# A change to a kernel

A Trainium2 kernel in raw Bass. Each change is traced through the code before it is run; then its result is given, and at the end why.

## The inputs

From the reference program:

~~~python
kernel_name = 'mk_gnn_preln_d4_gnn_r32_d1a783'
~~~

The reference program's inputs, by name, type and shape:

~~~text
x: float32 [3125, 64]
src: int32 [53125]
dst: int32 [53125]
edge_attr_32: float32 [53125, 32]
edge_type_3: int32 [53125]
edge_weight: float32 [53125]
edge_weight1: float32 [53125, 1]
L0_gnn_weight: float32 [3, 64, 64]
L0_gnn_w_ih: float32 [192, 64]
L0_gnn_w_hh: float32 [192, 64]
L0_gnn_b_ih: float32 [192]
L0_gnn_b_hh: float32 [192]
L0_gnn_gamma: float32 [64]
L0_gnn_beta: float32 [64]
L1_gnn_W1p: float32 [128, 64]
L1_gnn_b1p: float32 [128]
L1_gnn_W1n: float32 [128, 64]
L1_gnn_b1n: float32 [128]
L1_gnn_W2p: float32 [64, 128]
L1_gnn_b2p: float32 [64]
L1_gnn_W2n: float32 [64, 128]
L1_gnn_b2n: float32 [64]
L2_gnn_w1: float32 [2, 64, 64]
L2_gnn_root1: float32 [64, 64]
L2_gnn_b1: float32 [64]
L2_gnn_w2: float32 [2, 64, 64]
L2_gnn_root2: float32 [64, 64]
L2_gnn_b2: float32 [64]
L3_gnn_W1: float32 [5, 64, 128]
L3_gnn_b1: float32 [5, 128]
L3_gnn_W2: float32 [5, 128, 64]
L3_gnn_b2: float32 [5, 64]
L3_gnn_We1: float32 [5, 32, 64]
L3_gnn_be1: float32 [5, 64]
L3_gnn_We2: float32 [5, 64, 64]
L3_gnn_be2: float32 [5, 64]
L3_gnn_res_w: float32 [5]
L3_gnn_dot_scale: float32 [5]
L3_gnn_ln_g: float32 [5, 64]
L3_gnn_ln_b: float32 [5, 64]
~~~

## The kernel

This version passes the check below. Parts that the changes do not touch are left out, as marked.

~~~python
import concourse.bass as bass
from concourse import mybir
from contextlib import ExitStack
F32 = mybir.dt.float32
I32 = mybir.dt.int32
BF16 = mybir.dt.bfloat16
F16 = mybir.dt.float16
ALU = mybir.AluOpType
ACT = mybir.ActivationFunctionType
AX = mybir.AxisListType.X
N, D, E, ED, L3L, REL = 3125, 64, 53125, 32, 5, 3
TP, TB = 125, 25
# ... lines 13 to 23 left out
PARTS = 3
# ... lines 25 to 31 left out
def gnn_kernel(nc, a, out):
    ctx = ExitStack()
    with ctx:
# ... lines 35 to 68 left out
        x = sb("x", [TP, TB, D])
        h = sb("h", [TP, TB, D])
        y = sb("y", [TP, TB, D])
        wide = sb("wide", [TP, TB, 2 * D])
        hid_t = sb("hid_t", [128, TB * 128])
# ... lines 74 to 79 left out
        raw_f = hid_t[0:G, 0:5 * GE].rearrange("p (k i) -> p k i", i=GE)
        h_t = sb("h_t", [D + 1, TB, TP])
# ... lines 82 to 84 left out
        deg = sb("deg", [TP, TB, 3])
        ndinv = sb("ndinv", [TP, TB])
        mean = sb("mean", [TP, TB])
        nbias = sb("nbias", [TP, TB])
        var = sb("var", [TP, TB])
        scratch = wide[:, :, :].rearrange("p b c -> p (b c)")
# ... lines 91 to 93 left out
        stats = sb("stats", [TP, TB, 6])
        parts_n = TB * PARTS * D
        parts = [sb("parts", [TP, TB, PARTS * D], BF16)[:, :, :],
                 acc2_all[0:TP, 0:parts_n // 2].bitcast(BF16).rearrange("p (b c) -> p b c", b=TB)]
        src_hot = [t.bitcast(BF16).rearrange("p (b c) -> p b c", b=TB) for t in (scratch[:, :], hid_t[0:TP, :])]
        src_bc = sb("src_bc", [128, 2, 2 * 128], F16)
        node_i = sb("node_i", [TP, TB], I32)
        node_no = sb("node_no", [TP, TB, 128], F16)
# ... lines 102 to 135 left out
        dve_done, act_done, pe_step, ps_read, pool_done = (
            sem("dve_done"), sem("act_done"), sem("pe_step"), sem("ps_read"), sem("pool_done"))
# ... lines 138 to 142 left out
        stored, h_ready, var_ready, std_ready = sem("stored"), sem("h_ready"), sem("var_ready"), sem("std_ready")
        swh_sum, swh_ready, deg_turned, deg_read = (
            sem("swh_sum"), sem("swh_ready"), sem("deg_turned"), sem("deg_read"))
        gates_done, rz_ready, pre_ready, cand_ready, hnew_ready, hnew_turned, ht_ready = (
            sem("gates_done"), sem("rz_ready"), sem("pre_ready"), sem("cand_ready"),
            sem("hnew_ready"), sem("hnew_turned"), sem("ht_ready"))
# ... lines 149 to 164 left out
        def linked(eng, done):
            count = [0]
            def link(ins):
                count[0] += 1
                ins.then_inc(done, 1)
                eng.wait_ge(done, count[0])
            return link
        def by_tile(t):
            return t.rearrange("c (p b) -> c b p", b=TB)
        def row_bc(ap2, width):
            return ap2.unsqueeze(2).to_broadcast([ap2.shape[0], ap2.shape[1], width])
        def const_bc(ap1):
            return ap1.unsqueeze(1).to_broadcast([ap1.shape[0], TB, ap1.shape[1]])
        def bcast_rows(ap1, parts):
            return ap1.unsqueeze(0).to_broadcast([parts, ap1.shape[0]])
        N_CLEAR = 10
        with nc.Block() as block:
            @block.gpsimd
            def _(pool):
# ... lines 184 to 189 left out
                nc.gpsimd.iota(node_i[:], pattern=[[1, TB]], base=-MID, channel_multiplier=TB).then_inc(pool_done, 1)
# ... lines 191 to 198 left out
            def _(v):
                for t in (dstrel, src_f, type_f, weight, h_t, y, spline_w, first_row, w1pn):
                    nc.vector.memset(t[:], 0.0).then_inc(dve_done, 1)
                nc.vector.memset(epsc[:], LN_EPS).then_inc(dve_done, 1)
                v.wait_ge(dve_done, 10)
                nc.vector.memset(h_t[D:D + 1, :, :], 1.0).then_inc(dve_done, 1)
                v.wait_ge(pool_done, 5)
                nc.vector.tensor_copy(iota0[:], iota_i[:]).then_inc(dve_done, 1)
                nc.vector.tensor_copy(node_no[:], row_bc(node_i[:], 128)).then_inc(dve_done, 1)
                nc.vector.memset(src_bc[:], 0.0).then_inc(dve_done, 1)
                v.wait_ge(dve_done, 14)
            @block.sync
            def _(sp):
# ... lines 212 to 214 left out
                for k, name in enumerate(("src", "dst", "edge_type_3")):
# ... lines 216 to 219 left out
                sp.dma_start(raw_i[G - 1:G, 1, tail:GE], a["dst"][E - (GE - tail):E].unsqueeze(0)).then_inc(loads, 16)
# ... lines 221 to 225 left out
                sp.dma_start(x[:], a["x"].rearrange("(p b) c -> p b c", b=TB)).then_inc(loads, 16)
# ... lines 227 to 293 left out
        rejoin()
        HALF = 13
        def node_stats(v, link, src):
            for b in range(TB):
                s = nc.vector.bn_stats(stats[:, b, :], src[:, b, :])
            link(s)
            gap = nbias
            link(nc.vector.tensor_tensor(gap[:], stats[:, :, 1], stats[:, :, 4], op=ALU.subtract))
            link(nc.vector.tensor_tensor(gap[:], gap[:], gap[:], op=ALU.mult))
            link(nc.vector.tensor_tensor(var[:], stats[:, :, 2], stats[:, :, 5], op=ALU.add))
            link(nc.vector.tensor_scalar(var[:], var[:], 1.0 / D, None, ALU.mult))
            nc.vector.scalar_tensor_tensor(var[:], gap[:], 0.25, var[:], ALU.mult, ALU.add).then_inc(var_ready, 1)
            link(nc.vector.tensor_tensor(mean[:], stats[:, :, 1], stats[:, :, 4], op=ALU.add))
            link(nc.vector.tensor_scalar(mean[:], mean[:], 0.5, None, ALU.mult))
            v.wait_ge(std_ready, 1)
            link(nc.vector.reciprocal(var[:], var[:]))
            nc.vector.scalar_tensor_tensor(nbias[:], mean[:], -1.0, var[:], ALU.mult, ALU.mult).then_inc(norm_ready, 1)
        def norm_tiles_dve(v, link, src, dst):
            for b in range(HALF):
                s = nc.vector.tensor_scalar(dst[:, b, :], src[:, b, :], mean[:, b:b + 1], var[:, b:b + 1],
                                            ALU.subtract, ALU.mult)
            link(s)
        def norm_tiles_act(act, src, dst, func, done):
            act.wait_ge(var_ready, 1)
            nc.scalar.activation(var[:], var[:], ACT.Sqrt, bias=epsc[0:TP, :]).then_inc(std_ready, 1)
            act.wait_ge(norm_ready, 1)
            for b in range(HALF, TB):
                s = nc.scalar.activation(dst[:, b, :], src[:, b, :], func, bias=nbias[:, b:b + 1],
                                         scale=var[:, b:b + 1])
            s.then_inc(done, 1)
        def layer_norm_relu(v, link, src, dst, done):
            node_stats(v, link, src)
            norm_tiles_dve(v, link, src, dst)
            nc.vector.tensor_scalar(dst[:, 0:HALF, :], dst[:, 0:HALF, :], 0.0, None, ALU.max).then_inc(done, 1)
        def make_parts(v, link, rows, left, out_parts):
            for k in range(PARTS):
                part = out_parts[..., k * D:(k + 1) * D]
# ... lines 331 to 336 stand in the diff
            nc.vector.tensor_copy(win_row[:], first_row[:]).then_inc(windows_set, 1)
        table_h = table[0:N, :].rearrange("(p b) c -> p b c", b=TB)
        table_n = table[N:2 * N, :].rearrange("(p b) c -> p b c", b=TB)
        def flat(ap):
            return ap.rearrange("p a b -> p (a b)")
        def node_cols(ap, b):
            return ap[:, b:b + TB * (TP - 1) + 1:TB]
        with nc.Block() as block:
            @block.vector
            def _(v):
                link = linked(v, dve_done)
                link(nc.vector.tensor_copy(flat(raw_f[:, 0:3, :]), flat(raw_i)))
                link(nc.vector.tensor_reduce(first[:, 0:1], raw_f[:, 1, :], AX, ALU.min))
                link(nc.vector.tensor_reduce(last[:], raw_f[:, 1, :], AX, ALU.max))
                link(nc.vector.tensor_tensor(first[:, 1:2], last[:], first[:, 0:1], op=ALU.subtract))
                nc.vector.tensor_scalar(raw_f[:, 1, :], raw_f[:, 1, :], first[:, 0:1], None,
                                        ALU.subtract).then_inc(targets_local, 1)
                for k, dst in ((0, src_f), (1, dstrel), (2, type_f), (3, weight)):
                    v.wait_ge(pe_step, k + 1)
                    nc.vector.tensor_copy(dst[:, 0:G, :],
                                          ps[:, k, 0:EJ * G].rearrange("p (j g) -> p g j", j=EJ)).then_inc(ps_read, 1)
                v.wait_ge(pe_step, 5)
                nc.vector.tensor_copy(spline_w[:, 0:G, :, 1],
                                      ps[:, 4, 0:EJ * G].rearrange("p (j g) -> p g j", j=EJ)).then_inc(ps_read, 1)
                v.wait_ge(pe_step, 6)
                nc.vector.tensor_copy(first_row[:, 0:G], ps[0:1, 5, 0:G]).then_inc(ps_read, 1)
                nc.vector.tensor_copy(span_row[:], ps[0:1, 5, 128:128 + G]).then_inc(ps_read, 1)
                v.wait_ge(ps_read, 7)
                nc.vector.tensor_scalar(spline_w[:, :, :, 0], spline_w[:, :, :, 1], -1.0, 1.0, ALU.mult, ALU.add)
                for r in range(REL):
                    nc.vector.scalar_tensor_tensor(rel_w[:, :, :, r], type_f[:], float(r), weight[:],
                                                   ALU.is_equal, ALU.mult)
                for t in (sign_w, deg_w):
                    nc.vector.tensor_scalar(t[:, :, :, 0], weight[:], 0.0, None, ALU.max)
                    nc.vector.tensor_scalar(t[:, :, :, 1], weight[:], -1.0, 0.0, ALU.mult, ALU.max)
                nc.vector.memset(deg_w[:, :, :, 2], 1.0)
                link(nc.vector.tensor_copy(src_i[:], src_f[:]))
                link(nc.vector.tensor_scalar(type_f[:], weight[:], 0.0, float(N), ALU.is_lt, ALU.mult))
                link(nc.vector.tensor_tensor(srcsign_i[:], type_f[:], src_f[:], op=ALU.add))
                link(nc.vector.tensor_reduce(span_row[:, 0:1], span_row[:], AX, ALU.max))
                link(nc.vector.tensor_copy(span[:, 0:1], span_row[:, 0:1]))
                link(nc.vector.tensor_scalar(span[:, 0:1], span[:, 0:1], WIN.bit_length() - 1, None,
                                             ALU.logical_shift_right))
                link(nc.vector.tensor_scalar(span[:, 0:1], span[:, 0:1], 1.0, None, ALU.add))
                w3 = raw_f[:, 3, :].rearrange("g (p j) -> g j p", j=EJ)[:, EJ - 1, :]
                s3 = raw_f[:, 0, :].rearrange("g (p j) -> g j p", j=EJ)[:, EJ - 1, :]
                link(nc.vector.tensor_scalar(rows16[:, 0, :], s3, float(-MID), None, ALU.add))
                for k, op in ((1, ALU.is_lt), (2, ALU.is_ge)):
                    link(nc.vector.tensor_scalar(sign16[:], w3, 0.0, NEVER, op, ALU.mult))
# ... lines 386 to 399 stand in the diff
                nc.gpsimd.affine_select(out=raw_f[:, 1, :], in_=raw_f[:, 1, :], compare_op=ALU.is_ge, fill=FAR,
                                        base=E - 1, pattern=[[-1, GE]], channel_multiplier=-GE).then_inc(pool_done, 1)
                pool.wait_ge(pool_done, 1)
            @block.tensor
            def _(pe):
                for m in (0, 1):
                    for g in range(3):
                        t = nc.tensor.transpose(ps[0:D, 6, (3 * m + g) * D:(3 * m + g + 1) * D],
                                                gru_nat[:, m, g, :], ident[0:D, 0:D])
                t.then_inc(weights_turned, 1)
                for k in range(2):
                    nc.tensor.transpose(ps[0:D, 7, k * 128:(k + 1) * 128], w1_nat[:, k, :], ident[:, :])
                for k in range(2):
                    t = nc.tensor.transpose(ps[:, 7, 256 + k * D:256 + (k + 1) * D], w2_nat[:, k, :], ident[0:D, 0:D])
                t.then_inc(weights_turned, 1)
                pe.wait_ge(targets_local, 1)
                for k in range(5):
                    if k == 1:
                        pe.wait_ge(pool_done, 1)
                    for j in range(EJ):
                        t = nc.tensor.transpose(ps[:, k, j * G:(j + 1) * G],
                                                raw_f[:, k, :].rearrange("g (p j) -> g j p", j=EJ)[:, j, :],
                                                ident[0:G, 0:G])
                    t.then_inc(pe_step, 1)
                for k in range(2):
                    t = nc.tensor.transpose(ps[0:1, 5, k * 128:k * 128 + G], first[:, k:k + 1], ident[0:G, 0:G])
                t.then_inc(pe_step, 1)
                pe.wait_ge(act_done, 5)
                for r in range(REL):
                    t = nc.tensor.transpose(ps[0:D, 6, r * D:(r + 1) * D], wrel[:, r, :], ident[0:D, 0:D])
# ... lines 430 to 436 left out
            def _(act):
# ... lines 438 to 452 left out
                norm_tiles_act(act, x, h, ACT.Relu, h_ready)
                act.wait_ge(act_done, 8)
            @block.sync
            def _(sp):
# ... lines 457 to 469 left out
                sp.wait_ge(h_ready, 2)
# ... lines 471 to 483 left out
        def gather_rows(pool, rows, both):
            with pool.Fori(0, G // UN) as i:
                for s in range(UN):
                    pool.wait_ge(idx_ready[s], i + 1)
                    pool.sem_inc(idx_seen, 1)
# ... lines 489 to 506 left out
        def hot_half(q, half, both, signed):
            e0 = 0 if both or signed else 1
            b0, b1 = (0, 13) if half == 0 else (13, TB)
# ... lines 510 to 515 left out
        def gather_pe(q, odd, signed, bank):
            terms = [(k, b) for k in range(1 + signed) for b in range(TB)]
            for n, (k, b) in enumerate(terms):
                c0 = k * 128 if signed else odd * 128
                m = nc.tensor.matmul(ps[:, bank, 0:PARTS * D], src_hot[q][:, b, c0:c0 + 128], parts[k][:, b, :],
# ... lines 521 to 532 left out
        def step_gather_pe(pe, i, s, both, signed):
            if on_pe(s, both):
                pe.wait_ge(hot_ready, i * 2 + s // 2 + 2)
                pe.wait_ge(rows_summed, i * UN + s + 1 if both else i * 2 + s // 2 + 1)
                gather_pe((s // 2 + 1) % 2, s % 2, signed, 6 + s % 2)
# ... lines 538 to 563 left out
        def weighted_pass(index, weights, R, first_layer, both):
# ... lines 565 to 568 left out
            with nc.Block(no_gpsimd_drain=True) as block:
# ... lines 570 to 612 left out
                def _(act):
                    if first_layer:
                        act.sem_inc(attr_kept, 2)
                    with act.Fori(0, G // UN) as i:
                        for s in range(UN):
# ... lines 618 to 625 left out
                            if first_layer:
                                act.wait_ge(attr_turned, g + 1)
                                act.sem_inc(attr_seen, 1)
# ... lines 629 to 631 left out
                def _(pe):
                    first_gather_pe(pe, both, signed)
                    with pe.Fori(0, G // UN) as i:
                        for s in range(UN):
                            g = i * UN + s
                            step_gather_pe(pe, i, s, both, signed)
# ... lines 638 to 656 left out
                def _(sp):
# ... lines 658 to 663 left out
                    def load(g, s, parts=128):
                        rows = attr[bass.ds(g * GE, parts * EJ), :]
                        sp.dma_start(attr_in[0:parts, s, :],
# ... lines 667 to 692 left out
                    load(G - 1, UN - 1, parts=whole)
# ... lines 694 to 709 left out
        C4 = chunks(TB, 4)
        C8 = chunks(TB, 8)
        def tiles4(bank, b0, b1, parts=D):
            return ps[0:parts, bank, 0:(b1 - b0) * TP].rearrange("p (b n) -> p b n", n=TP)
        CG = [(0, 8), (8, 15), (15, 21), (21, TB)]
        with nc.Fori(0, 2):
            weighted_round(src_i, rel_w, REL, first_layer=True)
            with nc.Block() as block:
                @block.tensor
                def _(pe):
                    def gates(q):
                        b0, b1 = CG[q]
# ... lines 722 to 730 left out
                    def turn(q):
                        pe.wait_ge(hnew_ready, q + 1)
                        b0, b1 = CG[q]
# ... lines 734 to 739 left out
                    for b in range(TB):
                        m = nc.tensor.transpose(ps[0:TP, 7, 3 * b:3 * b + 3], node_cols(acc2[D:D + 3], b),
                                                ident[D:D + 3, D:D + 3])
                    m.then_inc(deg_turned, 1)
                    for q in range(len(CG)):
                        if q == 1:
                            pe.wait_ge(deg_read, 1)
                        if q >= 2:
                            pe.wait_ge(ht_ready, 2 * q - 2)
                        gates(q)
                        if q >= 1:
                            turn(q - 1)
                    turn(len(CG) - 1)
                def gate_bank(q):
                    n = CG[q][1] - CG[q][0]
                    return ps[0:TP, 4 * (q % 2):4 * (q % 2) + 4, :].rearrange("p k (t c) -> p (k t) c", t=2)[:, 0:n, :]
                @block.scalar
                def _(act):
                    def keep(q):
                        b0, b1 = CG[q]
                        for c in range(-(-(b1 - b0) // 4)):
                            act.wait_ge(hnew_turned, 2 * q + c + 1)
                            t0, t1 = b0 + 4 * c, min(b1, b0 + 4 * c + 4)
                            nc.scalar.copy(h_t[0:D, t0:t1, :], tiles4(4 * (q % 2) + c, t0, t1)).then_inc(ht_ready, 1)
                    for q, (b0, b1) in enumerate(CG):
                        act.wait_ge(gates_done, q + 1)
                        nc.scalar.activation(rz[:, q % 2, 0:b1 - b0, :], gate_bank(q)[:, :, D:3 * D],
                                             ACT.Sigmoid).then_inc(rz_ready, 1)
                        act.wait_ge(pre_ready, q + 1)
                        nc.scalar.activation(cand[:, q % 2, 0:b1 - b0, :], cand[:, q % 2, 0:b1 - b0, :],
                                             ACT.Tanh).then_inc(cand_ready, 1)
                        if q >= 1:
                            keep(q - 1)
                    keep(len(CG) - 1)
# ... lines 774 to 779 stand in the diff
                        n = b1 - b0
                        t = gate_bank(q)
                        r_, z_ = rz[:, q % 2, 0:n, 0:D], rz[:, q % 2, 0:n, D:2 * D]
                        cn, mx = cand[:, q % 2, 0:n, :], mix[:, q % 2, 0:n, :]
                        v.wait_ge(rz_ready, q + 1)
                        link(nc.vector.tensor_tensor(cn, r_, t[:, :, 3 * D:4 * D], op=ALU.mult))
                        link(nc.vector.tensor_tensor(cn, cn, t[:, :, 0:D], op=ALU.add))
                        nc.vector.tensor_tensor(cn, cn, b_in[:].unsqueeze(1).to_broadcast([TP, n, D]),
                                                op=ALU.add).then_inc(pre_ready, 1)
                        v.wait_ge(cand_ready, q + 1)
# ... lines 790 to 799 stand in the diff
                    sp.dma_start(table_h, h[:]).then_inc(stored, 16)
                    sp.wait_ge(stored, 16)
                @block.gpsimd
                def _(pool):
                    pool.wait_ge(gates_done, len(CG))
                    nc.gpsimd.memset(acc01[:], 0.0).then_inc(pool_done, 1)
                    nc.gpsimd.memset(acc2[:], 0.0).then_inc(pool_done, 1)
                    pool.wait_ge(pool_done, 2)
            rejoin()
        def start_sums_pe(pe):
            for c, (b0, b1) in enumerate(C4):
                if c >= 2:
                    pe.wait_ge(ps_read, c - 1)
                for b in range(b0, b1):
                    t = nc.tensor.transpose(ps[:, 4 + c % 2, (b - b0) * TP:(b - b0 + 1) * TP], wide[:, b, :],
                                            ident[0:TP, 0:TP])
                t.then_inc(pe_step, 1)
        def signed_parts(v, link):
            for k in range(2):
                make_parts(v, link, wide[:, :, k * D:(k + 1) * D],
                           hid_t[0:TP, :].rearrange("p (b k c) -> p b k c", b=TB, k=2)[:, :, k, :], parts[k])
        def start_sums_act(act):
            for c, (b0, b1) in enumerate(C4):
                act.wait_ge(pe_step, c + 1)
                nc.scalar.copy(by_tile(acc01[:, 0:N])[:, b0:b1, :], tiles4(4 + c % 2, b0, b1, 128)).then_inc(ps_read, 1)
        with nc.Block() as block:
            @block.vector
            def _(v):
                link = linked(v, dve_done)
                h_flat = flat(h_t[0:D])
                for c, (n0, n1) in enumerate(chunks(N, 512)):
# ... lines 831 to 849 left out
                layer_norm_relu(v, link, x, h, h_ready)
                v.wait_ge(h_ready, 2)
                for k in range(2):
                    nc.vector.tensor_tensor(wide[:, :, k * D:(k + 1) * D], h[:], row_bc(deg[:, :, k], D),
# ... lines 854 to 856 left out
                first_windows(v)
            @block.scalar
            def _(act):
# ... lines 860 to 864 left out
                for c, (b0, b1) in enumerate(C8):
                    nc.scalar.activation(hid_t[0:D, b0 * TP:b1 * TP], flat(h_t[0:D, b0:b1, :]), ACT.Identity,
                                         bias=bnsc[:, 1:2], scale=bnsc[:, 0:1]).then_inc(swh_ready, 1)
                norm_tiles_act(act, x, h, ACT.Relu, h_ready)
                start_sums_act(act)
            @block.tensor
            def _(pe):
                for c, (b0, b1) in enumerate(C8):
                    pe.wait_ge(swh_ready, c + 1)
                    if c >= 2:
                        pe.wait_ge(deg_read, c - 1)
                    for b in range(b0, b1):
                        t = nc.tensor.transpose(ps[0:TP, 2 + c % 2, (b - b0) * D:(b - b0 + 1) * D],
                                                hid_t[0:D, b * TP:(b + 1) * TP], ident[0:D, 0:D])
# ... lines 879 to 882 left out
            def _(sp):
                sp.wait_ge(tables_ready, 1)
                sp.dma_start(table_h, wide[:, :, 0:D]).then_inc(stored, 16)
                sp.wait_ge(tables_ready, 2)
                sp.dma_start(table_n, wide[:, :, D:2 * D]).then_inc(stored, 16)
# ... lines 888 to 890 left out
        C2 = chunks(TB, 2)
        with nc.Block() as block:
            @block.tensor
            def _(pe):
                def second(c):
                    b0, b1 = C4[c]
                    pe.wait_ge(h_ready, c + 1)
                    if c >= 2:
                        pe.wait_ge(ht_ready, c - 1)
                    for b in range(b0, b1):
                        m = nc.tensor.transpose(ps[:, 2 + c % 2, (b - b0) * TP:(b - b0 + 1) * TP], wide[:, b, :],
                                                ident[0:TP, 0:TP])
                    m.then_inc(hnew_turned, 1)
                def third(c):
# ... lines 905 to 908 left out
                    for b in range(b0, b1):
                        m = nc.tensor.matmul(ps[0:TP, 6 + c % 2, (b - b0) * 128:(b - b0 + 1) * 128],
                                             hid_t[:, b * TP:(b + 1) * TP], flat(w2pn[:]), start=True, stop=True)
                    m.then_inc(gates_done, 1)
                for c, (b0, b1) in enumerate(C2):
                    if c >= 2:
                        pe.wait_ge(swh_ready, c - 1)
# ... lines 916 to 931 left out
            def _(act):
                for c, (b0, b1) in enumerate(C4):
                    act.wait_ge(hnew_turned, c + 1)
                    nc.scalar.copy(hid_t[:, b0 * TP:b1 * TP], ps[:, 2 + c % 2, 0:(b1 - b0) * TP]).then_inc(ht_ready, 1)
                start_sums_act(act)
            @block.vector
            def _(v):
                def first_out(c):
                    b0, b1 = C2[c]
                    v.wait_ge(swh_sum, c + 1)
                    for b in range(b0, b1):
                        o = (b - b0) * 256
                        m = nc.vector.scalar_tensor_tensor(wide[:, b, :], ps[0:TP, c % 2, o:o + 128], deg[:, b, 0:1],
# ... lines 945 to 947 left out
                    for b in range(b0, b1):
                        o = (b - b0) * 256 + 128
                        m = nc.vector.scalar_tensor_tensor(wide[:, b, :], ps[0:TP, c % 2, o:o + 128], ndinv[:, b:b + 1],
                                                           wide[:, b, :], ALU.mult, ALU.add)
                    m.then_inc(swh_ready, 1)
                def next_tables(c):
                    b0, b1 = C4[c]
                    v.wait_ge(gates_done, c + 1)
                    nc.vector.tensor_tensor(
                        wide[:, b0:b1, :].rearrange("p b (k e) -> p b k e", k=2),
# ... lines 958 to 960 left out
                for c, (b0, b1) in enumerate(C4):
# ... lines 962 to 964 left out
                    v.wait_ge(swh_ready, min(2 * c + 2, len(C2)))
                    nc.vector.tensor_scalar(wide[:, b0:b1, :], wide[:, b0:b1, :], 0.0, None, ALU.max).then_inc(h_ready, 1)
# ... lines 967 to 971 left out
                signed_parts(v, linked(v, dve_done))
                first_windows(v)
            @block.sync
            def _(sp):
                sp.wait_ge(deg_read, len(C4))
                sp.dma_start(table_h, wide[:, :, 0:D]).then_inc(stored, 16)
                sp.dma_start(table_n, wide[:, :, D:2 * D]).then_inc(stored, 16)
# ... lines 979 to 988 left out
            m.then_inc(hnew_turned, 1)
        def keep_nodes(act, c):
            b0, b1 = C4[c]
            act.wait_ge(hnew_turned, c + 1)
            nc.scalar.copy(h_t[0:D, b0:b1, :], tiles4(6 + c % 2, b0, b1)).then_inc(ht_ready, 1)
        with nc.Block() as block:
            @block.tensor
            def _(pe):
                for c, (b0, b1) in enumerate(C4):
                    if c >= 2:
                        pe.wait_ge(swh_ready, c - 1)
                    for b in range(b0, b1):
                        m = nc.tensor.transpose(ps[0:TP, c % 2, (b - b0) * 128:(b - b0 + 1) * 128],
                                                node_cols(acc01, b), ident[:, :])
                    m.then_inc(swh_sum, 1)
                pe.wait_ge(h_ready, 2)
                for c in range(len(C4)):
                    turn_nodes(pe, h, c)
            @block.vector
            def _(v):
                link = linked(v, dve_done)
                for c, (b0, b1) in enumerate(C4):
                    v.wait_ge(swh_sum, c + 1)
                    nc.vector.tensor_tensor(
                        wide[:, b0:b1, :].rearrange("p b (k e) -> p b k e", k=2),
                        ps[0:TP, c % 2, 0:(b1 - b0) * 128].rearrange("p (b k e) -> p b k e", k=2, e=D),
                        deg[:, b0:b1, 0:2].unsqueeze(3).to_broadcast([TP, b1 - b0, 2, D]),
                        op=ALU.mult).then_inc(swh_ready, 1)
                v.wait_ge(swh_ready, len(C4))
                link(nc.vector.tensor_tensor(h[:], wide[:, :, 0:D], wide[:, :, D:2 * D], op=ALU.subtract))
# ... lines 1019 to 1027 stand in the diff
                for c in range(len(C4)):
                    keep_nodes(act, c)
            @block.gpsimd
            def _(pool):
                pool.wait_ge(swh_sum, len(C4))
                nc.gpsimd.memset(acc01[:], 0.0).then_inc(pool_done, 1)
                pool.wait_ge(pool_done, 1)
            @block.sync
            def _(sp):
                sp.wait_ge(h_ready, 2)
                sp.dma_start(table_h, h[:]).then_inc(stored, 16)
                sp.wait_ge(stored, 16)
        rejoin()
        with nc.Fori(0, 2) as l:
            weighted_round(src_i, spline_w, 2, both=True)
            with nc.Block() as block:
                @block.tensor
                def _(pe):
                    pe.wait_ge(cleared, 1)
                    for c, (b0, b1) in enumerate(C4):
                        if c >= 2:
                            pe.wait_ge(swh_ready, c - 1)
                        for b in range(b0, b1):
                            o = 2 * (b - b0) * D
                            nc.tensor.matmul(ps[0:TP, c % 2, o:o + D], node_cols(acc01, b), spl[:, S_W:S_W + D],
                                             start=True, stop=True)
                            m = nc.tensor.matmul(ps[0:TP, c % 2, o + D:o + 2 * D], h_t[:, b, :],
                                                 spl[0:D + 1, S_ROOT:S_ROOT + D], start=True, stop=True)
                        m.then_inc(swh_sum, 1)
                        if c >= 1:
                            pe.wait_ge(swh_ready, c)
                            turn_nodes(pe, h, c - 1)
                    pe.wait_ge(swh_ready, len(C4))
# ... lines 1061 to 1066 stand in the diff
                        t = ps[0:TP, c % 2, 0:(b1 - b0) * 128].rearrange("p (b k e) -> p b k e", k=2, e=D)
                        nc.vector.tensor_tensor(wide[:, b0:b1, 0:D], t[:, :, 0, :], row_bc(deg[:, b0:b1, 2], D),
                                                op=ALU.mult).then_inc(part_ready, 1)
# ... lines 1070 to 1078 stand in the diff
                        keep_nodes(act, c)
                @block.gpsimd
                def _(pool):
                    pool.wait_ge(swh_sum, len(C4))
                    nc.gpsimd.memset(acc01[:], 0.0).then_inc(pool_done, 1)
                    pool.wait_ge(pool_done, 1)
                @block.sync
                def _(sp):
                    sp.wait_ge(swh_ready, len(C4))
                    sp.dma_start(table_h, h[:]).then_inc(stored, 16)
                    sp.wait_ge(stored, 16)
            rejoin()
        with nc.Block() as block:
            @block.vector
            def _(v):
                link = linked(v, dve_done)
                link(nc.vector.tensor_tensor(x[:], x[:], h[:], op=ALU.add))
                layer_norm_relu(v, link, x, y, h_ready)
            @block.scalar
            def _(act):
                norm_tiles_act(act, x, y, ACT.Relu, h_ready)
        rejoin()
        with nc.Fori(0, L3L) as l:
            with nc.Block() as block:
                @block.tensor
                def _(pe):
                    def first_product(c):
                        b0, b1 = C4[c]
                        pe.wait_ge(ht_ready, c + 1)
                        if c == 0:
                            pe.wait_ge(loads, 16)
# ... lines 1110 to 1113 left out
                    def second_product(c):
                        b0, b1 = C4[c]
                        pe.wait_ge(cand_ready, c + 1)
                        if c >= 2:
                            pe.wait_ge(swh_ready, c - 1)
                        for b in range(b0, b1):
                            m = nc.tensor.matmul(ps[0:TP, 2 + c % 2, (b - b0) * D:(b - b0 + 1) * D],
                                                 hid_t[:, b * TP:(b + 1) * TP], eg[:, C_W2:C_W2 + D],
                                                 start=True, stop=True)
                        m.then_inc(gates_done, 1)
                    turn_nodes(pe, y, 0)
                    for c in range(len(C4)):
                        if c + 1 < len(C4):
                            turn_nodes(pe, y, c + 1)
                        first_product(c)
                        if c >= 1:
                            second_product(c - 1)
                    second_product(len(C4) - 1)
                @block.scalar
                def _(act):
                    keep_nodes(act, 0)
                    for c, (b0, b1) in enumerate(C4):
                        if c + 1 < len(C4):
                            keep_nodes(act, c + 1)
                        act.wait_ge(swh_sum, c + 1)
                        nc.scalar.activation(hid_t[:, b0 * TP:b1 * TP], ps[:, c % 2, 0:(b1 - b0) * TP], ACT.Identity,
                                             bias=eg[:, C_B1:C_B1 + 1]).then_inc(rz_ready, 1)
                @block.vector
                def _(v):
                    def leaky(c):
                        b0, b1 = C4[c]
                        v.wait_ge(rz_ready, c + 1)
                        t = hid_t[:, b0 * TP:b1 * TP]
                        nc.vector.scalar_tensor_tensor(t, t, 0.1, t, ALU.mult, ALU.max).then_inc(cand_ready, 1)
                    def table_rows(c):
                        b0, b1 = C4[c]
                        v.wait_ge(gates_done, c + 1)
                        nc.vector.tensor_tensor(
# ... lines 1152 to 1165 stand in the diff
                    pool.wait_ge(pool_done, 1)
                @block.sync
                def _(sp):
                    sp.dma_start(eg[:], eg_dram[bass.ds(l, 1)].rearrange("a p c -> (a p) c")).then_inc(loads, 16)
                    sp.wait_ge(swh_ready, len(C4))
                    sp.dma_start(table_h, h[:]).then_inc(stored, 16)
                    sp.wait_ge(stored, 16)
            rejoin()
            with nc.Fori(0, SPAN):
                with nc.Block(no_gpsimd_drain=True) as block:
                    @block.gpsimd
                    def _(pool):
                        gather_rows(pool, N, False)
                    @block.sync
                    def _(sp):
                        for q in range(2):
                            load_sources(sp, src_rows, q, q)
                        source_loop(sp, src_rows)
                    @block.scalar
                    def _(act):
                        with act.Fori(0, (G + 2) // 2) as i:
                            for s in range(2):
                                act.wait_ge(hid_sum, i * 2 + s + 1)
                                nc.scalar.activation(hid_e[:, s, :], ps[:, 2 + s, 0:256], ACT.Identity,
                                                     bias=eg[:, C_BE1:C_BE1 + 1]).then_inc(hid_biased, 1)
                    @block.tensor
                    def _(pe):
                        def hidden(g, s):
                            for k in range(2):
                                m = nc.tensor.matmul(ps[:, 2 + s, 128 * k:128 * k + 128],
                                                     eg[:, C_WE1 + 128 * k:C_WE1 + 128 * k + 128],
                                                     attr_t[:, bass.ds(g, 1), :].rearrange("p a c -> p (a c)"),
                                                     start=True, stop=True)
                            m.then_inc(hid_sum, 1)
                        def gates(s):
                            for k in range(2):
                                m = nc.tensor.matmul(ps[:, 4 + s, 128 * k:128 * k + 128], hid_e[:, s, 128 * k:128 * k + 128],
                                                     eg[:, C_WE2:C_WE2 + 128], start=True, stop=True)
                            m.then_inc(gate_done, 1)
                        hidden(0, 0)
                        hidden(1, 1)
                        pe.wait_ge(hid_ready, 1)
                        gates(0)
                        first_gather_pe(pe, False, False)
                        with pe.Fori(0, G // UN) as i:
                            for s in range(UN):
                                g = i * UN + s
# ... lines 1213 to 1224 stand in the diff
                            v.wait_ge(hid_biased, g + 1)
                            nc.vector.scalar_tensor_tensor(hid_e[:, s, :], hid_e[:, s, :], 0.1, hid_e[:, s, :],
                                                           ALU.mult, ALU.max).then_inc(hid_ready, 1)
                        for s in range(UN):
                            copy_index(src_i, s, s).then_inc(idx_ready[s], 1)
                        build_onehot(0, 0).then_inc(onehot_ready, 1)
                        v.wait_ge(onehot_ready, 1)
                        leak(0, 0)
                        leak(1, 1)
                        first_hot_dve(v, False, False)
                        with v.Fori(0, G // UN) as i:
                            for s in range(UN):
                                g = i * UN + s
                                m = msg[:, s % 2].rearrange("p j c -> p (j c)")
                                v.wait_ge(gate_done, g + 1)
                                nc.vector.tensor_tensor(m, eg[:, C_BE2:C_BE2 + 256], ps[:, 4 + s % 2, 0:256],
                                                        op=ALU.add).then_inc(gate_biased, 1)
                                v.wait_ge(gate_biased, g + 1)
                                rows_here(v, i, s, False)
                                nc.vector.tensor_tensor(m, gath[:, s].rearrange("p j c -> p (j c)"), m,
                                                        op=ALU.mult).then_inc(msg_ready, 1)
                                build_onehot(g + 1, (s + 1) % 2).then_inc(onehot_ready, 1)
                                step_hot_dve(v, i, s, False, False)
                                col = v.value_load(win_row[0:1, bass.ds(g, 1)], min_val=0, max_val=N)
                                v.wait_ge(summed, g + 1)
                                nc.vector.tensor_tensor(acc01[0:D, bass.ds(col, WIN)], acc01[0:D, bass.ds(col, WIN)],
                                                        ps[0:D, s % 2, 0:WIN], op=ALU.add).then_inc(acc_added, 1)
                                copy_index(src_i, g + UN, s).then_inc(idx_ready[s], 1)
                                step_sum_dve(v, i, s, False)
                                leak(g + 2, s % 2)
# ... lines 1255 to 1258 left out
            with nc.Block() as block:
                @block.tensor
                def _(pe):
                    for c, (b0, b1) in enumerate(C8):
                        if c >= 2:
                            pe.wait_ge(swh_ready, c - 1)
# ... lines 1265 to 1269 left out
                def _(v):
                    link = linked(v, dve_done)
                    link(nc.vector.tensor_tensor(eg[:, C_RES:C_RES + 1], eg[:, C_RES:C_RES + 1],
                                                 eg[:, C_DOT:C_DOT + 1], op=ALU.mult))
                    for c, (b0, b1) in enumerate(C8):
                        v.wait_ge(swh_sum, c + 1)
                        nc.vector.scalar_tensor_tensor(flat(y[:, b0:b1, :]), ps[0:TP, c % 2, 0:(b1 - b0) * D],
                                                       eg[0:TP, C_RES:C_RES + 1], flat(y[:, b0:b1, :]),
                                                       ALU.mult, ALU.add).then_inc(swh_ready, 1)
                    v.wait_ge(swh_ready, len(C8))
                    node_stats(v, link, y)
                    norm_tiles_dve(v, link, y, h)
                    v.wait_ge(h_ready, 1)
# ... lines 1283 to 1285 left out
                def _(act):
                    norm_tiles_act(act, y, h, ACT.Identity, h_ready)
            rejoin()
        with nc.Block() as block:
            @block.vector
            def _(v):
                nc.vector.tensor_tensor(x[:], x[:], y[:], op=ALU.add).then_inc(h_ready, 1)
            @block.sync
            def _(sp):
                sp.wait_ge(h_ready, 1)
                sp.dma_start(out.rearrange("(p b) c -> p b c", b=TB), x[:]).then_inc(out_done, 16)
# ... lines 1297 to 1311 left out
~~~

## The check

Each version is built for the chip and then run in the instruction-level simulator with its race detector on. The run must end, and the outputs must be finite and agree with the reference within bounds. A version can fail by a data race, a semaphore race, a deadlock, NaN or inf, wrong values, a read of memory that it has not written, or a refusal by the build. The simulator fills memory that was never written with NaN and refuses most reads of bytes that still belong to an earlier tile. The race detector takes semaphore waits and drains, with what follows from them, as order. Queue order serves between TensorE's matmuls and transposes, except in the row-tile case below; on another engine it does not order a compute instruction's write after an earlier compute instruction's read, whatever the distance. It also counts as data races, when nothing orders them, two engines on one PSUM bank and 32-partition quadrant, reads included; two matmuls from different row tiles of one tiling mode into one bank and quadrant; and two Pool instructions in which different Q7 cores both read or both write the same 16 partitions, the cores being counted from each operand's start partition. A wait on an engine's compute instruction covers its earlier compute instructions. Most reads of SBUF or PSUM bytes last written under another tensor's name are refused, padding included.

## Change 1, to the kernel above

~~~diff
--- before.py
+++ after.py
@@ -331,6 +331,9 @@
                 link(nc.vector.tensor_copy(part, rows if k == 0 else left))
                 if k < PARTS - 1:
                     link(nc.vector.tensor_tensor(left, rows if k == 0 else left, part, op=ALU.subtract))
+        def parts_of_h(v, link, b0, b1):
+            left = hid_t[0:TP, :].rearrange("p (b k c) -> p b k c", b=TB, k=2)[:, b0:b1, 0, :]
+            make_parts(v, link, h[:, b0:b1, :], left, parts[0][:, b0:b1, :])
         def first_windows(v):
             nc.vector.tensor_copy(iota[:], iota0[:]).then_inc(windows_set, 1)
             nc.vector.tensor_copy(win_f[:], first_row[:]).then_inc(windows_set, 1)
@@ -386,14 +389,15 @@
                     link(nc.vector.tensor_tensor(rows16[:, k, :], sign16[:], rows16[:, 0, :], op=ALU.add))
                 v.sem_inc(rows16_ready, 1)
                 layer_norm_relu(v, link, x, h, h_ready)
-                v.wait_ge(h_ready, 2)
-                make_parts(v, link, h[:], wide[:, :, 0:D], parts[0])
+                first_windows(v)
+                parts_of_h(v, link, 0, HALF)
                 link(nc.vector.tensor_tensor(b1pn[:, 0], b1pn[:, 0], b1pn[:, 1], op=ALU.subtract))
                 link(nc.vector.tensor_tensor(b2pn[:, 0], b2pn[:, 0], b2pn[:, 1], op=ALU.subtract))
                 v.wait_ge(act_done, 3)
                 link(nc.vector.tensor_tensor(w_hh[D:D + 1, 0:2, :], w_hh[D:D + 1, 0:2, :], w_ih[D:D + 1, 1:3, :],
                                              op=ALU.add))
-                first_windows(v)
+                v.wait_ge(h_ready, 2)
+                parts_of_h(v, link, HALF, TB)
             @block.gpsimd
             def _(pool):
                 pool.wait_ge(targets_local, 1)
@@ -774,6 +778,7 @@
                 @block.vector
                 def _(v):
                     link = linked(v, dve_done)
+                    first_windows(v)
                     v.wait_ge(deg_turned, 1)
                     nc.vector.tensor_copy(deg[:], ps[0:TP, 7, 0:3 * TB].rearrange("p (b k) -> p b k", k=3)).then_inc(deg_read, 1)
                     for q, (b0, b1) in enumerate(CG):
@@ -790,10 +795,9 @@
                         link(nc.vector.tensor_tensor(mx, y[:, b0:b1, :], cn, op=ALU.subtract))
                         link(nc.vector.tensor_tensor(mx, mx, z_, op=ALU.mult))
                         nc.vector.tensor_tensor(h[:, b0:b1, :], cn, mx, op=ALU.add).then_inc(hnew_ready, 1)
-                    v.wait_ge(hnew_ready, len(CG))
-                    make_parts(v, link, h[:], wide[:, :, 0:D], parts[0])
-                    link(nc.vector.tensor_copy(y[:], h[:]))
-                    first_windows(v)
+                        v.wait_ge(hnew_ready, q + 1)
+                        link(nc.vector.tensor_copy(y[:, b0:b1, :], h[:, b0:b1, :]))
+                        parts_of_h(v, link, b0, b1)
                 @block.sync
                 def _(sp):
                     sp.wait_ge(hnew_ready, len(CG))
@@ -1019,9 +1023,10 @@
                 link(nc.vector.tensor_tensor(h[:], h[:], const_bc(b2pn[:, 0]), op=ALU.add))
                 link(nc.vector.scalar_tensor_tensor(flat(x[:]), flat(h[:]), 0.0, flat(x[:]), ALU.max, ALU.add))
                 layer_norm_relu(v, link, x, h, h_ready)
+                first_windows(v)
+                parts_of_h(v, link, 0, HALF)
                 v.wait_ge(h_ready, 2)
-                make_parts(v, link, h[:], wide[:, :, 0:D], parts[0])
-                first_windows(v)
+                parts_of_h(v, link, HALF, TB)
             @block.scalar
             def _(act):
                 norm_tiles_act(act, x, h, ACT.Relu, h_ready)
@@ -1061,6 +1066,8 @@
                     turn_nodes(pe, h, len(C4) - 1)
                 @block.vector
                 def _(v):
+                    link = linked(v, dve_done)
+                    first_windows(v)
                     nc.vector.tensor_copy(spl[:], spl_all[:, bass.ds(l, 1), :].rearrange("p a c -> p (a c)")).then_inc(cleared, 1)
                     for c, (b0, b1) in enumerate(C4):
                         v.wait_ge(swh_sum, c + 1)
@@ -1070,9 +1077,8 @@
                         v.wait_ge(part_ready, c + 1)
                         nc.vector.tensor_tensor(h[:, b0:b1, :], wide[:, b0:b1, 0:D], t[:, :, 1, :],
                                                 op=ALU.add).then_inc(swh_ready, 1)
-                    v.wait_ge(swh_ready, len(C4))
-                    make_parts(v, linked(v, dve_done), h[:], wide[:, :, 0:D], parts[0])
-                    first_windows(v)
+                        v.wait_ge(swh_ready, c + 1)
+                        parts_of_h(v, link, b0, b1)
                 @block.scalar
                 def _(act):
                     for c in range(len(C4)):
@@ -1152,14 +1158,19 @@
                             h[:, b0:b1, :], ps[0:TP, 2 + c % 2, 0:(b1 - b0) * D].rearrange("p (b e) -> p b e", e=D),
                             eg[0:TP, C_B2:C_B2 + D].unsqueeze(1).to_broadcast([TP, b1 - b0, D]),
                             op=ALU.add).then_inc(swh_ready, 1)
+                    link = linked(v, dve_done)
+                    def table_parts(c):
+                        b0, b1 = C4[c]
+                        v.wait_ge(swh_ready, c + 1)
+                        make_parts(v, link, h[:, b0:b1, :], wide[:, b0:b1, 0:D], parts[0][:, b0:b1, :])
                     first_windows(v)
                     for c in range(len(C4)):
                         leaky(c)
                         if c >= 1:
                             table_rows(c - 1)
+                            table_parts(c - 1)
                     table_rows(len(C4) - 1)
-                    v.wait_ge(swh_ready, len(C4))
-                    make_parts(v, linked(v, dve_done), h[:], wide[:, :, 0:D], parts[0])
+                    table_parts(len(C4) - 1)
                 @block.gpsimd
                 def _(pool):
                     nc.gpsimd.memset(acc01[0:D, :], 0.0).then_inc(pool_done, 1)
@@ -1213,12 +1224,12 @@
                                 pe.wait_ge(hid_ready, g + 2)
                                 gates((s + 1) % 2)
                                 hidden(g + 2, s % 2)
-                                step_gather_pe(pe, i, s, False, False)
                                 pe.wait_ge(msg_ready, g + 1)
                                 for j in range(EJ):
                                     m = nc.tensor.matmul(ps[0:D, s % 2, 0:WIN], msg[:, s % 2, j, :],
                                                          onehot[:, s % 2, j, :], start=(j == 0), stop=(j == EJ - 1))
                                 m.then_inc(summed, 1)
+                                step_gather_pe(pe, i, s, False, False)
                     @block.vector
                     def _(v):
                         def leak(g, s):
~~~

### Trace

1. Diff, in order.
 - New `parts_of_h`: reads `h[:, b0:b1]`, uses `hid_t[0:TP]` as `left`, writes `parts[0]`.
 - Setup block: `first_windows(v)` moves ahead. The split of `h` runs in halves, 0..13 before `v.wait_ge(h_ready, 2)` and 13..25 after it.
 - GRU block: `first_windows` goes first. Each q waits `hnew_ready`, copies `y`, then splits its slice.
 - Layer-norm block before the spline rounds: same halves as setup.
 - Spline block: one `link`, `first_windows` first, split per C4 chunk behind `swh_ready`.
 - Level-3 node block: `table_parts(c)` per chunk, with `wide` as scratch.
 - Level-3 edge loop, PE: `step_gather_pe` moves behind the matmuls that increment `summed`.

2. Shape and legality of `parts_of_h`. `hid_t` has 25*128 = 3200 columns. As `(b k c)` with k=2 and c=64, the slice `[:, b0:b1, 0, :]` is [125, n, 64], the shape of `h[:, b0:b1, :]`. `parts[0][:, b0:b1, :]` is [125, n, 192], and k = 0, 1, 2 cut 64 columns each. `left` is written at k=0 before k=1 reads it, and each operation is linked. All operands are in SBUF and start at partition 0. No new allocation is made. This closes.

3. Does `hid_t` still hold live data in the setup block? `raw_f` lies on it. PE reads `raw_f` for k=0..4 and increments `pe_step` to 5, and to 6 after `first`. The vector engine waits `pe_step` 5 and 6. The pool's `affine_select` precedes PE's k=1 through `pool_done`. The vector reads `w3` and `s3` are each inside `link(...)` before `layer_norm_relu`. The printed users are therefore finished. ACT lines 438 to 452 and sync lines 457 to 469 are left out, and no verdict rests on them.

4. Setup block, first half: who orders the write of `h[:, 0:13]` before the split reads it? `layer_norm_relu` ends with `norm_tiles_dve` and `link(s)`, which covers the normalisation writes. One more instruction follows: `nc.vector.tensor_scalar(dst[:, 0:HALF, :], dst[:, 0:HALF, :], 0.0, None, ALU.max).then_inc(done, 1)`. It rewrites `h[:, 0:13, :]`, and its completion goes to `h_ready`, not to `dve_done`. No wait stands behind it inside the function.

5. The next vector instructions are the three copies of `first_windows`: `iota`, `win_f`, `win_row`. Each carries only `.then_inc(windows_set, 1)` and none is followed by a wait. Then `make_parts` issues `tensor_copy(part, rows)` with rows = `h[:, 0:13, :]`. Its `link` waits after the copy, not before it. The last value of `dve_done` waited for before that read is the one at `link(s)`, which precedes the max. The removed order was `v.wait_ge(h_ready, 2)` ahead of the whole split. It now stands behind `parts_of_h(v, link, 0, HALF)`.

6. Could something else give the order? ACT's half increments the same `h_ready`, but the vector engine waits on nothing between the max and the copy. The link after the first copy covers the max only from the second operation on. The Trainium skill's Vector engine page says the drain between vector operations does not make a same-engine read-after-write safe. It also measures that one intervening operation removed the stale read on the chip. Here three intervene, so on silicon the data may well be right. The check, however, takes semaphore waits and drains as order; among compute instructions it gives queue order to TensorE's matmuls and transposes only, except in the row-tile case. The write of `h[:, 0:13]` and its read have neither between them. The passing code puts a wait at such a place: `spline_w` is written at `ps_read` 5, two more copies follow, and `v.wait_ge(ps_read, 7)` precedes its next use.

7. The layer-norm block before the spline rounds repeats this: `layer_norm_relu(v, link, x, h, h_ready)`, `first_windows(v)`, `parts_of_h(v, link, 0, HALF)`, and only then `v.wait_ge(h_ready, 2)`. The second half is sound in both blocks, since `h_ready` 2 needs the max and ACT's last tile.

8. GRU block, q=0 (0..8): the add writes `h` and increments `hnew_ready` to 1. `v.wait_ge(hnew_ready, 1)` follows, then the linked copy into `y[:, 0:8]`. The earlier read of that slice in `mx` was linked. At q=2 (15..21) the wait is 3, and at q=3 (21..25) it is 4. PE's `turn` and the DMA only read `h`. `hid_t` has no printed user in this block, and `wide` is no longer written by the split. This closes with the wait.

9. Spline block, C4 chunks: the `h` write increments `swh_ready` to c+1 and the wait is c+1. `link` counts from one closure, 5 per chunk, and `first_windows` does not touch `dve_done`, so the counts agree. The chunk's `wide` reads are finished at that wait, and `left` lies in `hid_t`, which the printed PE and ACT lines do not use.

10. Level-3 node block: `hid_t` is busy with `first_product` results, so `wide[:, b0:b1, 0:D]` serves as scratch. c=0 waits `swh_ready` 1, and the last chunk waits len(C4). One `link` object serves all chunks. PE's `second_product(c)` for c>=2 waits `swh_ready` c-1, which `table_rows` gives before `table_parts`, so no cycle appears.

11. Level-3 edge loop: at g, PE waits `msg_ready` g+1, sums into bank s%2, increments `summed`, then waits `hot_ready` and `rows_summed` for the gather into bank 6+s%2. The vector engine gives `msg_ready` before `step_hot_dve` and waits `summed` g+1 after it, then runs `step_sum_dve`. `summed` now depends on less than before. The banks are disjoint. The bodies of the hot and sum helpers are left out, but the printed order shows no cycle.

12. Weighing: steps 4 to 6 find a read of `h[:, 0:13]` after an unwaited vector write, on every schedule and already in the setup block, with step 7 as its twin. The remaining doubt is whether three intervening instructions count as order for a read after a write. The check names semaphore waits and drains, and neither is there. The forecast is a data race, met first in the setup block.

Verdict before the run: it fails with a data race (chance of passing: 24 in 100).

### Result

The version failed with a data race.

~~~text
RaceCondition: Single-core race (core 0)
READ(h) without proper synchronization with prior op WRITE(h) which is DVE instruction #95, but this READ is only synchronized with DVE instructions through #94.
Prior Instruction I-295 : DVE TensorScalarPtr wait:S[dve_done]>=25 out=[dt.float32@h_set:[[1600, 125], [1, 832]]] in=[dt.float32@h_set:[[1600, 125], [1, 832]], 0] op0=AluOpType.max reverse0=False op1=AluOpType.bypass reverse1=False apply_transpose=False is_tensor_scalar_addr=False is_scalar_tensor_tensor=False is_tensor_tensor_scan=False negate_second_output=False  update:S[h_ready]++1
Current Instruction I-299 : DVE TensorCopy out=[dt.bfloat16@parts_set:[[4800, 125], [192, 13], [1, 64]]] in=[dt.float32@h_set:[[1600, 125], [1, 832]]]  update:S[dve_done]++1
~~~

## Trying a fix

Steps 4 to 6 found it: I-295 is the max in `layer_norm_relu`, DVE #95, signalled only on `h_ready`; I-299 copies `h[:, 0:13]` knowing DVE through #94. The max needs its own wait. `h_ready` 1 could come from ACT. Mending the helper also cures step 7's twin.

~~~diff
--- before.py
+++ after.py
@@ -325,5 +325,6 @@
             node_stats(v, link, src)
             norm_tiles_dve(v, link, src, dst)
-            nc.vector.tensor_scalar(dst[:, 0:HALF, :], dst[:, 0:HALF, :], 0.0, None, ALU.max).then_inc(done, 1)
+            link(nc.vector.tensor_scalar(dst[:, 0:HALF, :], dst[:, 0:HALF, :], 0.0, None, ALU.max))
+            v.sem_inc(done, 1)
         def make_parts(v, link, rows, left, out_parts):
             for k in range(PARTS):
~~~

`link` now waits for the max on `dve_done` before `first_windows` and the first half's copy, and `v.sem_inc(done, 1)` keeps `h_ready` at two in all, as `rows16_ready` is already signalled. Each such block counts one more on `dve_done`, within the same closure. The remaining risk is a second fault hidden so far: the earlier `first_windows`, left-out users of `hid_t`, or the reordered gather in the level-3 loop. Those look likely sound. Chance of passing: 75 in 100.

The patched version passed the check.

The run confirms the link on the max and the moved `h_ready` increment; the patched version was not run on a chip. The patch cures the fault: a real wait now stands before the copy, and the reordered splits stay. It also makes `first_windows` wait for the max, which those copies do not need. The helper's other callers take the extra wait too. A drain before the first half's split in the two affected blocks alone would be narrower, and it was not run. A wait for `h_ready` 2 there would put the first half behind ACT's tiles again. The forecast's "likely sound" for left-out users of `hid_t` was a guess.

## Why change 1 failed

The rule that decides comes from the check: waits and drains make order, and among compute instructions queue order serves TensorE's matmuls and transposes only, except in the row-tile case. A link orders what comes after its wait, so it cannot protect the read of the very instruction that it wraps. Before the change, `v.wait_ge(h_ready, 2)` stood ahead of the whole split and protected both halves.

On a chip harm is unlikely. The Trainium skill's Vector engine page says the drain does not make such a read safe, but it also measures that one intervening Vector operation removes the stale read, and here three stand between. This sequence was not run on a chip.

The trace in hindsight. The forecast was right, and by the real cause; steps 4 to 6 decided it. The result settles the doubt of step 12: three intervening Vector instructions do not count as order for the checker. The twin in step 7 was not reached in the failing run; the patched version links the max in the shared function, so it lacks both. Steps 3 and 11 left unprinted lines open, and the patched version's pass brought no fault to light there.

To carry over. When a change moves a semaphore wait later past a consumer, check which earlier accesses to the consumer's data, on the same engine or another, were ordered before it only by that wait. A link placed after the consumer's first instruction does not cover that instruction's own read.
